# Pacing of the per-window row gathers on the Pool queue in phase 2, with a running count of the row-landing increments

A Trainium2 kernel in raw Bass, reviewed for correctness before it was run.

## The reference

~~~python
import numpy as np
import jax
import jax.numpy as jnp
def _softmax(x, axis=-1):
    return jax.nn.softmax(x, axis=axis)
def _gelu(x):
    return jax.nn.gelu(x, approximate=True)
def _silu(x):
    return jax.nn.silu(x)
def _sigmoid(x):
    return jax.nn.sigmoid(x)
def _layernorm(x, axis=-1, eps=1e-05):
    m = jnp.mean(x, axis=axis, keepdims=True)
    v = jnp.var(x, axis=axis, keepdims=True)
    return (x - m) / jnp.sqrt(v + eps)
def _scatter_add(tgt, idx, src, axis=0):
    return tgt.at[idx].add(src)
def _segment_sum(src, seg, n):
    return jax.ops.segment_sum(src, seg, n)
kernel_name = 'mk_gnn_ffn_d1_gnn_r8_e13afb'
def setup_inputs(seed: int=0):
    np.random.seed(seed)
    _w = jnp.asarray
    def _rec_inputs():
        import jax
        import jax.numpy as jnp
        _gk = jax.random.key(seed)
        x = -0.0001126 + 1 * jax.random.normal(jax.random.fold_in(_gk, 1), (3750, 256), jnp.float32)
        _s = jax.random.randint(jax.random.fold_in(_gk, 2), (60000,), 0, 3750, jnp.int32)
        _d = jax.random.randint(jax.random.fold_in(_gk, 3), (60000,), 0, 3750, jnp.int32)
        _loop = jnp.arange(3750, dtype=jnp.int32)
        src = jnp.concatenate([_s, _d, _loop])
        dst = jnp.concatenate([_d, _s, _loop])
        _o = jnp.argsort(dst, stable=True)
        src = src[_o]
        dst = dst[_o]
        edge_type_8 = jax.random.randint(jax.random.fold_in(_gk, 12), (123750,), 0, 8, jnp.int32)
        return (x, src, dst, edge_type_8)
    x, src, dst, edge_type_8 = _rec_inputs()
    def _L0_gnn_setup():
        import jax, jax.numpy as jnp
        import numpy as np
        N_NODES = 3750
        N_EDGES = 60000
        IN_FEAT = 256
        OUT_FEAT = 256
        N_RELS = 8
        N_HEADS = 4
        HEAD_DIM = OUT_FEAT // N_HEADS
        LEAKY_SLOPE = 0.2
        key = jax.random.key(seed)
        ks = jax.random.split(key, 8)
        inputs = jax.random.normal(ks[0], (N_NODES, IN_FEAT), dtype=jnp.float32)
        conv_weights = jax.random.normal(ks[1], (N_RELS, N_HEADS, IN_FEAT, HEAD_DIM), dtype=jnp.float32) * (1.0 / np.sqrt(IN_FEAT))
        attn_l = jax.random.normal(ks[2], (N_RELS, N_HEADS, HEAD_DIM), dtype=jnp.float32) * 0.1
        attn_r = jax.random.normal(ks[3], (N_RELS, N_HEADS, HEAD_DIM), dtype=jnp.float32) * 0.1
        h_bias = jax.random.normal(ks[4], (OUT_FEAT,), dtype=jnp.float32) * 0.02
        edge_src = jax.random.randint(ks[5], (N_EDGES,), 0, N_NODES, dtype=jnp.int32)
        edge_dst = jax.random.randint(ks[6], (N_EDGES,), 0, N_NODES, dtype=jnp.int32)
        edge_type = jax.random.randint(ks[7], (N_EDGES,), 0, N_RELS, dtype=jnp.int32)
        return {'inputs': inputs, 'conv_weights': conv_weights, 'attn_l': attn_l, 'attn_r': attn_r, 'h_bias': h_bias, 'edge_src': edge_src, 'edge_dst': edge_dst, 'edge_type': edge_type}
    _L0_gnn_all = _L0_gnn_setup()
    _L0_gnn_in = {k: v for k, v in _L0_gnn_all.items() if k in ('conv_weights', 'attn_l', 'attn_r', 'h_bias')}
    del _L0_gnn_all
    def _L0_ffn_setup():
        import jax, jax.numpy as jnp
        import numpy as np
        B, T, D, H, E = (16, 512, 256, 512, 8)
        key = jax.random.key(seed)
        ks = jax.random.split(key, 5)
        x = jax.random.normal(ks[0], (B, T, D), dtype=jnp.float32)
        gate_w = jax.random.normal(ks[1], (D, E), dtype=jnp.float32) * 0.02
        gate_b = jnp.zeros((E,), dtype=jnp.float32)
        W1 = jax.random.normal(ks[2], (E, D, H), dtype=jnp.float32) * 0.02
        b1 = jnp.zeros((E, H), dtype=jnp.float32)
        W2 = jax.random.normal(ks[3], (E, H, D), dtype=jnp.float32) * 0.02
        b2 = jnp.zeros((E, D), dtype=jnp.float32)
        return {'x': x, 'gate_w': gate_w, 'gate_b': gate_b, 'W1': W1, 'b1': b1, 'W2': W2, 'b2': b2}
    _L0_ffn_all = _L0_ffn_setup()
    _L0_ffn_in = {k: v for k, v in _L0_ffn_all.items() if k in ('gate_w', 'gate_b', 'W1', 'b1', 'W2', 'b2')}
    del _L0_ffn_all
    return {'x': x, 'src': src, 'dst': dst, 'edge_type_8': edge_type_8, 'L0_gnn_conv_weights': _L0_gnn_in['conv_weights'], 'L0_gnn_attn_l': _L0_gnn_in['attn_l'], 'L0_gnn_attn_r': _L0_gnn_in['attn_r'], 'L0_gnn_h_bias': _L0_gnn_in['h_bias'], 'L0_ffn_gate_w': _L0_ffn_in['gate_w'], 'L0_ffn_gate_b': _L0_ffn_in['gate_b'], 'L0_ffn_W1': _L0_ffn_in['W1'], 'L0_ffn_b1': _L0_ffn_in['b1'], 'L0_ffn_W2': _L0_ffn_in['W2'], 'L0_ffn_b2': _L0_ffn_in['b2']}
def reference(x, src, dst, edge_type_8, L0_gnn_conv_weights, L0_gnn_attn_l, L0_gnn_attn_r, L0_gnn_h_bias, L0_ffn_gate_w, L0_ffn_gate_b, L0_ffn_W1, L0_ffn_b1, L0_ffn_W2, L0_ffn_b2):
    import jax
    import jax.numpy as jnp
    def _L0_gnn_ref(inputs, conv_weights, attn_l, attn_r, h_bias, edge_src, edge_dst, edge_type):
        import jax, jax.numpy as jnp
        import numpy as np
        N_NODES = 3750
        N_EDGES = 60000
        IN_FEAT = 256
        OUT_FEAT = 256
        N_RELS = 8
        N_HEADS = 4
        HEAD_DIM = OUT_FEAT // N_HEADS
        LEAKY_SLOPE = 0.2
        feat_all = jnp.einsum('ni,rhid->rnhd', inputs, conv_weights)
        feat_src_e = feat_all[edge_type, edge_src]
        feat_dst_e = feat_all[edge_type, edge_dst]
        el = jnp.sum(feat_src_e * attn_l[edge_type], axis=-1)
        er = jnp.sum(feat_dst_e * attn_r[edge_type], axis=-1)
        e = jax.nn.leaky_relu(el + er, negative_slope=LEAKY_SLOPE)
        m = jax.ops.segment_max(e, edge_dst, num_segments=N_NODES)
        ex = jnp.exp(e - m[edge_dst])
        denom = jax.ops.segment_sum(ex, edge_dst, num_segments=N_NODES)
        alpha = ex / denom[edge_dst]
        h = jax.ops.segment_sum(alpha[..., None] * feat_src_e, edge_dst, num_segments=N_NODES)
        h = h.reshape(N_NODES, OUT_FEAT) + h_bias
        return h
    def _L0_ffn_ref(x, gate_w, gate_b, W1, b1, W2, b2):
        import jax, jax.numpy as jnp
        import numpy as np
        B, T, D, H, E = (16, 512, 256, 512, 8)
        Bb, Tt, Dd = x.shape
        Ee = gate_w.shape[1]
        xf = x.reshape(-1, Dd)
        N = xf.shape[0]
        logits = xf @ gate_w + gate_b
        probs = jax.nn.softmax(logits, axis=-1)
        top2_vals, top2_idx = jax.lax.top_k(probs, 2)
        cw = jnp.zeros((N, Ee), dtype=xf.dtype).at[jnp.arange(N)[:, None], top2_idx].add(top2_vals)
        def step(acc, params):
            w1, bb1, w2, bb2, we = params
            h = jax.nn.gelu(xf @ w1 + bb1, approximate=False)
            y = h @ w2 + bb2
            return (acc + we[:, None] * y, None)
        out, _ = jax.lax.scan(step, jnp.zeros_like(xf), (W1, b1, W2, b2, cw.T))
        return out.reshape(Bb, Tt, Dd)
    x = x + _L0_gnn_ref(_layernorm(x, axis=-1), L0_gnn_conv_weights, L0_gnn_attn_l, L0_gnn_attn_r, L0_gnn_h_bias, src, dst, edge_type_8)
    x = x + _L0_ffn_ref(_layernorm(x, axis=-1)[None], L0_ffn_gate_w, L0_ffn_gate_b, L0_ffn_W1, L0_ffn_b1, L0_ffn_W2, L0_ffn_b2)[0]
    return x
_drawn_inputs = setup_inputs
def setup_inputs(seed=0):
    import zlib
    import numpy as np
    out = dict(_drawn_inputs(seed))
    spreads = {'L0_ffn_gate_b': (0.0, 0.432), 'L0_ffn_b1': (0.0, 0.8), 'L0_ffn_b2': (0.0, 0.323)}
    factors = {'L0_gnn_h_bias': 2.984, 'L0_ffn_W1': 2.937, 'L0_ffn_W2': 2.762}
    for name, (base, spread) in spreads.items():
        noise = np.random.default_rng([zlib.crc32(name.encode()), seed]).standard_normal(out[name].shape)
        drawn = base * np.exp(spread * noise) if base else spread * noise
        out[name] = jnp.asarray(drawn.astype(out[name].dtype))
    for name, factor in factors.items():
        out[name] = (out[name] * factor).astype(out[name].dtype)
    return out
~~~

## The kernel before

This version passed the check below.

Parts that the change does not touch are left out, as marked.

~~~python
from contextlib import ExitStack
import concourse.bass as bass
from concourse import mybir
ALU = mybir.AluOpType
ACT = mybir.ActivationFunctionType
F32 = mybir.dt.float32
I32 = mybir.dt.int32
U32 = mybir.dt.uint32
BF16 = mybir.dt.bfloat16
AX_X = mybir.AxisListType.X
P = 128
SLOTS = 8
STATIC = 5
PAIRED = 4
CHUNK = 64
BIN = 63
SEARCH = 198
MASKED = -1.0e30
EPS = 1e-5
SLOPE = 0.2
class Steps:
    def __init__(self, eng, sem, base=0):
# ... lines 23 to 26 left out
    def wait(self, back=0):
        if self.n - back > 0 or not isinstance(self.base, int):
            self.eng.wait_ge(self.sem, self.base + (self.n - back))
def bc(ap, axis, n):
# ... lines 31 to 48 left out
def rsqrt_column_steps(nc, st, y, v, h, t):
# ... lines 50 to 53 left out
    for _ in range(2):
# ... lines 55 to 61 left out
        st.wait()
def shift_steps(nc, st, out, block, diff, half, bits, width):
    src, bufs = block, (half, block, out)
    for i, by in enumerate((4, 2, 1)):
        n = width + by - 1
# ... lines 67 to 74 left out
def build(nc, x, src, dst, etype, conv, attn_l, attn_r, h_bias, gate_w, gate_b, W1, b1, W2, b2, out):
    N, D = x.shape
    E = src.shape[0]
    R, H, _, HD = conv.shape
    NE, _, HID = W1.shape
    KD, KH = D // P, HID // P
    HC = HD + 1
    AGG = H * HC
    ROW = AGG + H
    TN = 125
    T = N // TN
    J = N // TN
    EJ = E // TN
    W = -(-N // P)
    LAST = N - (W - 1) * P
    NF = E // SEARCH
    BW = CHUNK + SLOTS
    NB = E // SLOTS + 2
    NB += -NB % 16
    GN = NB * SLOTS + BW
    NBINS = BIN + 1
    assert TN * T == N and TN * EJ == E and EJ % SEARCH == 0 and D == H * HD and R * H == 32
    table = nc.dram_tensor("table", (N * R, ROW), F32).ap()
    node_tab = nc.dram_tensor("node_tab", (N, D + R * H), F32).ap()
    first_d = nc.dram_tensor("first_d", (NF,), F32).ap()
    edge_row = nc.dram_tensor("edge_row", (GN,), F32)
    blocks = nc.dram_tensor("blocks", (NB, BW), F32).ap()
    start_d = nc.dram_tensor("start_d", (N + 1,), F32).ap()
    ranked = nc.dram_tensor("ranked", (W * P, 4), I32).ap()
    nb_d = nc.dram_tensor("nb_d", (W, 2), I32).ap()
    ctx = ExitStack()
    def sem(name):
        return ctx.enter_context(nc.semaphore(name))
    with ctx:
        def sb(name, shape, dt=F32, stack=ctx):
            return stack.enter_context(nc.sbuf_tensor(name, shape, dt))
# ... lines 111 to 118 left out
def phase1(nc, sb, sem, env):
# ... lines 120 to 124 left out
    N, D, E, R, H, HD, KD, HC, AGG, ROW, TN, T, J, EJ, W, NF, BW, NB, GN, NBINS = (env[k] for k in (
        "N", "D", "E", "R", "H", "HD", "KD", "HC", "AGG", "ROW", "TN", "T", "J", "EJ", "W", "NF", "BW", "NB", "GN",
        "NBINS"))
    RH = R * H
    FEAT = R * D
    BANK = 512
    FB = FEAT // BANK
    RB = BANK // D
    GT = 10
    SPLIT = 8
    PAD = W * P - N
    JD = 16
    ctx = ExitStack()
    with ctx:
# ... lines 139 to 189 left out
        dchunk = wide[0:TN, 0:J * SEARCH].bitcast(I32).rearrange("p (j e) -> p j e", j=J)
        blk, half, diff = (wide[:, i * W * BW:(i + 1) * W * BW].rearrange("p (w k) -> p w k", w=W) for i in range(3))
        seek_a = t("seek_a", [TN, NF])
        signs = t("signs", [TN, J - JD])
# ... lines 194 to 199 left out
        feat_ps = [ctx.enter_context(nc.psum_tensor(f"feat_ps{b}", [P, BANK], F32)) for b in range(FB)]
        score_ps = ctx.enter_context(nc.psum_tensor("score_ps", [P, BANK], F32))
        tr_ps = [ctx.enter_context(nc.psum_tensor(f"tr_ps{i}", [P, BANK], F32)) for i in range(2)]
        off_ps = ctx.enter_context(nc.psum_tensor("off_ps", [P, BANK], F32))
# ... lines 204 to 304 left out
        def _(dve):
# ... lines 306 to 403 left out
            dve.wait_ge(blk_in, 16 * W)
            rows_f = half[:, :, 0:CHUNK]
            shift_steps(nc, st, rows_f, blk, diff, half, [bit_f[:, i, :] for i in range(3)], CHUNK)
            go(v.tensor_copy(idx_all[:], rows_f))
            low = blk[:, :, 0:CHUNK].bitcast(I32)
# ... lines 409 to 415 left out
        def _(act):
# ... lines 417 to 425 left out
            def transposed(i, par):
                act.wait_ge(tr_ok, i + 1)
                if not isinstance(i, int) or i >= 2:
                    act.wait_ge(score_ok, i - 1)
                a.copy(xnT[par][:], tr_ps[par][:, 0:KD * TN].rearrange("p (k n) -> p k n", k=KD)).then_inc(xnT_ok, 1)
            def evacuate(i, par, pair, ahead):
                if ahead > 1:
                    normalize(i + 2, par)
                if not isinstance(i, int) or i >= 2:
                    act.wait_ge(stored[par], 16 * pair)
                for b in range(FB):
# ... lines 437 to 470 left out
        def _(pe):
            m = nc.tensor
            def transposes(i, par):
                pe.wait_ge(xn_ok, i + 1)
                if not isinstance(i, int) or i >= 2:
                    pe.wait_ge(xnT_ok, i - 1)
                for k in range(KD):
# ... lines 478 to 480 left out
            def products(i, par, ahead=True):
                pe.wait_ge(xnT_ok, i + 1)
                for b in range(FB):
                    if b == FB // 2 and ahead:
                        transposes(i + 1, 1 - par)
                    if not isinstance(i, int) or i >= 1:
                        pe.wait_ge(feat_free[b], i)
                    for k in range(KD):
# ... lines 489 to 491 left out
            def node_scores(i, par):
                if not isinstance(i, int) or i >= 1:
                    pe.wait_ge(score_free, i)
                pe.wait_ge(wa_ok, 1)
# ... lines 496 to 498 left out
                last.then_inc(score_ok, 1)
            def tiles(lo, hi):
                with pe.Fori(lo, hi) as pair:
                    for par in range(2):
                        products(pair * 2 + par, par)
# ... lines 504 to 522 left out
def phase2(nc, sb, sem, env):
# ... lines 524 to 527 left out
    N, D, E, R, H, HD, HC, AGG, ROW, W, LAST, BW, NE, HID, KD, KH = (env[k] for k in (
        "N", "D", "E", "R", "H", "HD", "HC", "AGG", "ROW", "W", "LAST", "BW", "NE", "HID", "KD", "KH"))
    RH = R * H
    R1 = R + 1
    HALF = SLOTS // 2
    STEP = 2
    NS = STATIC * SLOTS
    LANES = 3
    ACT_LO, ACT_HI = 21, 32
    S1 = SLOTS + 1
    PAIRS = NE // 2
    assert PAIRED == 4 and STATIC == 5 and W % 2 == 0
    N_FRONT, N_EX, N_BEGIN, N_POST, N_GATE, N_MIX = 6, 18, 5, 16, 11, 1 + NE
    N_XFRONT, N_XEX, N_CHUNK = 7, 7, 25
    rows = [sb(f"rows{i}", [P, NS, ROW]) for i in range(2)]
    xrows = sb("xrows", [P, SLOTS, ROW])
    w1 = sb("w1", [P, NE, KD, HID])
# ... lines 545 to 548 left out
    gb = sb("gb", [P, NE])
    idx_st = [sb(f"idx_st{i}", [P, NS + 1], U32) for i in range(2)]
    idx_x = [sb(f"idx_x{i}", [P, CHUNK - NS], U32) for i in range(2)]
    xres = [sb(f"xres{i}", [P, D]) for i in range(2)]
    node_row = [sb(f"node_row{i}", [P, D + RH]) for i in range(2)]
    xo = [sb(f"xo{i}", [P, D]) for i in range(2)]
    oid = [sb(f"oid{i}", [P, 1], U32) for i in range(2)]
    typ_cur = [sb(f"typ_cur{i}", [P, CHUNK]) for i in range(2)]
    hot9 = sb("hot9", [P, NS, R1])
    er_hot = sb("er_hot", [P, NS, H, R1])
    score = sb("score", [P, NS, H])
    ebuf, diff, th, den, rden, ex = (sb(n, [P, H, NS]) for n in ("ebuf", "e_diff", "th", "den", "rden", "ex"))
    xebuf, xdiff, xth, xden, xrden, xex = (sb(n, [P, H, S1]) for n in ("xebuf", "xdiff", "xth", "xden", "xrden",
                                                                       "xex"))
    m_win = [sb(f"m_win{i}", [P, H]) for i in range(2)]
    m_new = sb("m_new", [P, H])
    acc = sb("acc", [P, H, HC])
    acc_f = acc[:].rearrange("p h c -> p (h c)")
    r4 = sb("r4", [P, H])
    valid = [sb(f"valid{i}", [P, 1]) for i in range(2)]
    hn = sb("hn", [P, D])
    st6 = sb("st6", [P, 6])
    mv2 = sb("mv2", [P, 2])
    varp = sb("varp", [P, 1])
    rstd2 = sb("rstd2", [P, 1])
    hcol = sb("hcol", [P, 1])
    tmp1 = sb("tmp1", [P, 1])
    z = sb("z", [P, D])
    zT = sb("zT", [P, KD, P])
    hT = [sb(f"hT{i}", [P, KH, P]) for i in range(2)]
    lg = sb("lg", [P, NE])
    mx8 = sb("mx8", [P, NE])
    ix8 = sb("ix8", [P, NE], U32)
    ixf = sb("ixf", [P, 2])
    nm = sb("nm", [P, 1])
    gth = sb("gth", [P, NE])
    gden = sb("gden", [P, NE])
    gp = sb("gp", [P, NE])
    gsum = sb("gsum", [P, 1])
    gmask = sb("gmask", [P, NE])
    cw = sb("cw", [P, NE])
    cwT = sb("cwT", [NE, P])
    coff = [sb(f"coff{i}", [P, 1]) for i in range(2)]
    xst = sb("xst", [P, 1])
    xst_i = sb("xst_i", [P, 1], I32)
    xblk = sb("xblk", [P, 1], U32)
    xbit_i = sb("xbit_i", [P, 3], I32)
    xbit = sb("xbit", [P, 3, 1])
    xraw = sb("xraw", [P, 1, BW])
    xhalf = sb("xhalf", [P, 1, BW])
    xby = sb("xby", [P, 1, BW])
    xidx_f = sb("xidx_f", [P, 1, CHUNK])
    xidx = sb("xidx", [P, CHUNK], U32)
    xlow = sb("xlow", [P, CHUNK], I32)
    xdeg = sb("xdeg", [P, 1])
    xmask = sb("xmask", [P, CHUNK])
    def bank(name):
        return env["ctx"].enter_context(nc.psum_tensor(name, [P, 512], F32))
    hid_ps = [bank(f"hid_ps{i}") for i in range(2)]
    y_ps = [bank(f"y_ps{i}") for i in range(2)]
    gate_ps, zt_ps = bank("gate_ps"), bank("zt_ps")
    fold_ps = env["ctx"].enter_context(nc.psum_tensor("fold_ps", [P, 1024], F32))
    lanes = fold_ps[:, 0:LANES * AGG].rearrange("p (k c) -> p k c", k=LANES)
    at = LANES * AGG
    ex_ps = fold_ps[:, at:at + H * NS].rearrange("p (h k) -> p h k", h=H)
    at += H * NS
    er9 = [fold_ps[:, at + i * H * R1:at + (i + 1) * H * R1].rearrange("p (h r) -> p h r", h=H) for i in range(2)]
    assert at + 2 * H * R1 <= 1024
    b2_ps = zt_ps[:, 256:256 + D]
    cwt_ps = gate_ps[0:NE, 128:256]
    w_in, w_in2, const_in = sem("w_in"), sem("w_in2"), sem("const_in")
    const_ok = sem("const_ok")
    idx_staged = sem("idx_staged")
    xidx_staged = sem("xidx_staged")
    row_landed = [[sem(f"row_landed{i}_{k}") for k in range(PAIRED)] for i in range(2)]
    xrow_landed = sem("xrow_landed")
    last_ready = sem("last_ready")
    xrows_ready = sem("xrows_ready")
    cleared = sem("cleared")
    node_landed = [sem(f"node_landed{i}") for i in range(2)]
    diff_ok, th_ok, den_ok = sem("diff_ok"), sem("th_ok"), sem("den_ok")
    xdiff_ok, xth_ok, xden_ok = sem("xdiff_ok"), sem("xth_ok"), sem("xden_ok")
    act_weighed = sem("act_weighed")
    freed = sem("freed")
    acc_ok = sem("acc_ok")
    xfolded = sem("xfolded")
    z_ok, ztr_ok, zT_ok = sem("z_ok"), sem("ztr_ok"), sem("zT_ok")
    logit_ok, gate_in, gth_ok, gden_ok, cw_ok, cwt_ok, cwT_ok, b2_ok = (sem(n) for n in (
        "logit_ok", "gate_in", "gth_ok", "gden_ok", "cw_ok", "cwt_ok", "cwT_ok", "b2_ok"))
    hid_ok, gelu_ok, w2_ok = sem("hid_ok"), sem("gelu_ok"), sem("w2_ok")
    out_ok, out_done = sem("out_ok"), [sem(f"out_done{i}") for i in range(2)]
    pool_passed, dve_passed = sem("pool_passed"), sem("dve_passed")
    clear_step = sem("clear_step")
    xblk_ok, xblk_in, xidx_ok = sem("xblk_ok"), sem("xblk_in"), sem("xidx_ok")
    (front_step, ex_step, begin_step, post_step, gate_step, mix_step, chunk_step, stage_step) = (
        sem(n) for n in ("front_step", "ex_step", "begin_step", "post_step", "gate_step", "mix_step",
                         "chunk_step", "stage_step"))
    xfront_step, xex_step = sem("xfront_step"), sem("xex_step")
    def after(eng, s, value):
        if not isinstance(value, int) or value > 0:
            eng.wait_ge(s, value)
    def windows(eng, window):
        for w in range(2):
            window(w, w, 0)
        with eng.Fori(1, W // 2) as j:
            for par in range(2):
                window(j * 2 + par, par, j)
    def within(w):
        return nc.s_assert_within(w, 2, W - 1, skip_runtime_bounds_check_because="the If around it bounds it")
    def next_window(eng, act_on, w, par, half):
        if isinstance(w, int) or par == 0:
            act_on(w + 1, 1 - par, half + par)
        else:
            with eng.If(w < W - 1):
                act_on(within(w + 1), 1 - par, half + par)
    def alone(eng, passed):
        eng.sem_inc(passed, 1)
    class Batches:
        def __init__(self, eng, name):
            self.eng = eng
            self.total = eng.alloc_register(f"{name}_total")
            eng.reg_mov(self.total, 0)
        def enter(self, w):
            more = self.eng.value_load(nb_row[0:1, bass.ds(w * 2, 1)], min_val=0, max_val=E // SLOTS + 1 - STATIC)
            return more + STATIC, (0 if isinstance(w, int) and w == 0 else self.eng.snap(self.total, min_val=0))
        def leave(self, w, nb, g):
            self.eng.reg_mov(self.total, (nb - STATIC) + g)
    def further_batches(eng, nb, batch, chunk):
        def chain(s, c, left):
            if s == SLOTS:
                return
            with eng.If(left > s):
                batch(s, c * SLOTS + s if not isinstance(c, int) else s, c)
                chain(s + 1, c, left)
        chain(STATIC, 0, nb)
        with eng.If(nb > SLOTS):
            with eng.Fori(1, (nb + (SLOTS - 1)) >> 3) as c:
                chunk(c)
                chain(0, c, nb - c * SLOTS)
    block = env["ctx"].enter_context(nc.Block())
    @block.sync
    def _(sp):
        w1_v = W1.rearrange("e (k p) n -> p e k n", p=P)
        w2_v = W2.rearrange("e (k p) n -> p e k n", p=P)
        for e in range(NE):
            sp.dma_start(w1[:, e], w1_v[:, e]).then_inc(w_in, 16)
            sp.dma_start(w2[:, e], w2_v[:, e]).then_inc(w_in2, 16)
        bt = Batches(sp, "sp")
        xuses = sp.alloc_register("xuses")
        uses = [sp.alloc_register(f"uses{i}") for i in range(2)]
        for reg in [xuses] + uses:
            sp.reg_mov(reg, 0)
        def relay(use, landed, degree, limits, slots, ready):
            sp.reg_add(use, use, 16 * HALF)
            for limit in limits:
                with sp.If(degree > limit):
                    sp.reg_add(use, use, 16 * slots)
            sp.wait_ge(landed, sp.snap(use, min_val=16 * HALF))
            sp.sem_inc(ready, 1)
        def degree_of(w):
            return sp.value_load(nb_row[0:1, bass.ds(w * 2 + 1, 1)], min_val=0, max_val=E)
        def last_static(w, par, half):
            relay(uses[par], row_landed[par][PAIRED - 1], degree_of(w), range(NS - 3 * HALF, NS, STEP), STEP,
                  last_ready)
        def window(w, par, half):
            nb, g = bt.enter(w)
            next_window(sp, last_static, w, par, half)
            degree = degree_of(w)
            def batch(s, i, c):
                relay(xuses, xrow_landed, degree, [i * SLOTS + HALF], HALF, xrows_ready)
            further_batches(sp, nb, batch, lambda c: None)
            bt.leave(w, nb, g)
        last_static(0, 0, 0)
        windows(sp, window)
    @block.gpsimd
    def _(pool):
        q = nc.gpsimd
        bt = Batches(pool, "pool")
        chunks = pool.alloc_register("pool_chunks")
        pool.reg_mov(chunks, 0)
        def gather(buf, landed, idx, slots, col=0):
            for k in slots:
                q.indirect_dma_start(buf[:, k, :], None, table,
                                     bass.IndirectOffsetOnAxis(idx[:, col + k:col + k + 1], 0)
                                     ).then_inc(landed, 16)
        def scatter(v, par, n=P):
            pool.wait_ge(out_ok, v + 1)
            alone(pool, pool_passed)
            q.indirect_dma_start(out, bass.IndirectOffsetOnAxis(oid[par][0:n, :], 0), xo[par][0:n, :],
                                 None).then_inc(out_done[par], 16)
        def static_rows(w, par, half):
            degree = pool.value_load(nb_row[0:1, bass.ds(w * 2 + 1, 1)], min_val=0, max_val=E)
            pool.wait_ge(idx_staged, w + 1)
            after(pool, begin_step, (w - 1) * N_BEGIN)
            alone(pool, pool_passed)
            q.indirect_dma_start(node_row[par][:], None, node_tab,
                                 bass.IndirectOffsetOnAxis(idx_st[par][:, NS:NS + 1], 0)
                                 ).then_inc(node_landed[par], 16)
            for s in range(PAIRED):
                if not isinstance(w, int) or w >= 2:
                    pool.wait_ge(freed, (w - 2) * PAIRED + (s + 1))
                    alone(pool, pool_passed)
                lo = s * SLOTS
                gather(rows[par], row_landed[par][s], idx_st[par], range(lo, lo + (HALF if s == 3 else SLOTS)))
            if isinstance(w, int):
                pool.wait_ge(cleared, 1)
            def more(lo):
                if lo < NS:
                    with pool.If(degree > lo):
                        gather(rows[par], row_landed[par][PAIRED - 1], idx_st[par], range(lo, lo + STEP))
                        more(lo + STEP)
            more(NS - 3 * HALF)
        def window(w, par, half):
            next_window(pool, static_rows, w, par, half)
            if not isinstance(w, int) or w >= 2:
                scatter(w - 2, par)
            nb, g = bt.enter(w)
            degree = pool.value_load(nb_row[0:1, bass.ds(w * 2 + 1, 1)], min_val=0, max_val=E)
            pool.wait_ge(xidx_staged, w + 1)
            alone(pool, pool_passed)
            def batch(s, i, c):
                pool.wait_ge(xfolded, g + (i - STATIC + 1))
                alone(pool, pool_passed)
                idx, lo = (idx_x[par], (s - STATIC) * SLOTS) if isinstance(c, int) else (xidx, s * SLOTS)
                gather(xrows, xrow_landed, idx, range(HALF), lo)
                with pool.If(degree > i * SLOTS + HALF):
                    gather(xrows, xrow_landed, idx, range(HALF, SLOTS), lo)
            def chunk(c):
                pool.reg_add(chunks, chunks, 1)
                n = pool.snap(chunks, min_val=1)
                pool.wait_ge(xblk_ok, n)
                alone(pool, pool_passed)
                q.indirect_dma_start(xraw[:, 0, :], None, blocks,
                                     bass.IndirectOffsetOnAxis(xblk[:], 0)).then_inc(xblk_in, 16)
                pool.wait_ge(xidx_ok, n)
            further_batches(pool, nb, batch, chunk)
            bt.leave(w, nb, g)
        static_rows(0, 0, 0)
        windows(pool, window)
        scatter(W - 2, 0)
        scatter(W - 1, 1, LAST)
        for i in range(2):
            pool.wait_ge(out_done[i], 16 * (W // 2))
    @block.vector
    def _(dve):
        v = nc.vector
        bt = Batches(dve, "dve")
        chunks = dve.alloc_register("dve_chunks")
        dve.reg_mov(chunks, 0)
        def begin(w, par, half):
            st = Steps(dve, begin_step, w * N_BEGIN)
            dve.wait_ge(node_landed[par], (half + 1) * 16)
            st.did(v.tensor_copy(er9[par][:, :, 0:R].rearrange("p h r -> p r h"),
                                 node_row[par][:, D:D + RH].rearrange("p (r h) -> p r h", r=R)))
            st.did(v.tensor_copy(xres[par][:], node_row[par][:, 0:D]))
            st.did(v.memset(coff[par][:], 0.0))
            st.did(v.tensor_copy(typ_cur[par][:], typ_all[:, bass.ds(w, 1), :].rearrange("p o k -> p (o k)")))
            st.did(v.tensor_scalar(valid[par][:], rank_sb[:, bass.ds(w, 1), 2], 0.0, None, ALU.is_gt))
            st.wait()
            assert st.n == N_BEGIN
        def scores(st, par, n, col, el, landed, out_e):
            hot, eh, sc = hot9[:, 0:n], er_hot[:, 0:n], score[:, 0:n]
            st.did(v.tensor_tensor(hot, bc(typ_cur[par][:, col], 2, R1), bc(slot_id[:, 0:R1], 1, n), ALU.is_equal))
            st.wait()
            st.did(v.tensor_tensor(eh, bc(er9[par], 1, n), bc(hot, 2, H), ALU.mult))
            st.wait()
            st.did(v.tensor_reduce(sc, eh, AX_X, ALU.add))
            st.wait()
            landed()
            st.did(v.tensor_tensor(sc, sc, el, ALU.add))
            st.wait()
            st.did(v.scalar_tensor_tensor(out=out_e.rearrange("p h k -> p k h"), in0=sc, scalar=SLOPE, in1=sc,
                                          op0=ALU.mult, op1=ALU.max))
            st.wait()
        def front(w, par, half):
            st = Steps(dve, front_step, w * N_FRONT)
            def landed():
                for s in range(PAIRED - 1):
                    dve.wait_ge(row_landed[par][s], (half + 1) * (16 * SLOTS))
                dve.wait_ge(last_ready, w + 1)
            scores(st, par, NS, slice(0, NS), rows[par][:, :, AGG:ROW], landed, ebuf[:])
            st.did(v.tensor_reduce(m_win[par][:], ebuf[:], AX_X, ALU.max))
            st.wait()
            v.tensor_tensor(diff[:], ebuf[:], bc(m_win[par][:], 2, NS), ALU.subtract).then_inc(diff_ok, 1)
            dve.wait_ge(diff_ok, w + 1)
            alone(dve, dve_passed)
            assert st.n == N_FRONT
        def exps(w):
            st = Steps(dve, ex_step, w * N_EX)
            dve.wait_ge(den_ok, w + 1)
            st.did(v.reciprocal(rden[:], den[:]))
            st.wait()
            st.did(v.tensor_scalar(ex[:], rden[:], 2.0, -1.0, ALU.mult, ALU.add))
            st.did(v.tensor_scalar(ex_ps, rden[:], 2.0, -1.0, ALU.mult, ALU.add))
            st.wait()
            return st
        def weighted(par, lo, hi, out=None):
            r = rows[par][:, lo:hi, 0:AGG].rearrange("p k (h c) -> p k h c", h=H)
            o = r if out is None else out.rearrange("p k (h c) -> p k h c", h=H)
            return v.tensor_tensor(o, r, bc(ex_ps[:, :, lo:hi].rearrange("p h k -> p k h"), 3, HC), ALU.mult)
        def add(par, lo, n=LANES):
            return v.tensor_tensor(lanes[:, 0:n], rows[par][:, lo:lo + n, 0:AGG], lanes[:, 0:n], ALU.add)
        def weigh_all(w, par, st, gate, between):
            st.did(weighted(par, 0, LANES, lanes))
            st.did(weighted(par, LANES, 12))
            for _ in range(2):
                next(gate, None)
            st.did(weighted(par, 12, ACT_LO))
            degree = dve.value_load(nb_row[0:1, bass.ds(w * 2 + 1, 1)], min_val=0, max_val=E)
            for _ in range(3):
                next(gate, None)
            st.wait()
            alone(dve, dve_passed)
            with dve.If(degree > PAIRED * SLOTS):
                weighted(par, PAIRED * SLOTS, NS)
                dve.drain()
                for lo, n in ((32, 3), (35, 3), (38, 2)):
                    add(par, lo, n)
                    dve.drain()
            for lo in (3, 6):
                st.did(add(par, lo))
                st.wait()
            dve.sem_inc(freed, 1)
            for _ in gate:
                pass
            for lo in (9, 12, 15):
                st.did(add(par, lo))
                st.wait()
            dve.sem_inc(freed, 1)
            st.did(add(par, 18))
            between()
            dve.wait_ge(act_weighed, w + 1)
            st.wait()
            st.did(add(par, 21))
            st.wait()
            dve.sem_inc(freed, 1)
            for lo in (24, 27):
                st.did(add(par, lo))
                st.wait()
            st.did(add(par, 30, 2))
            st.wait()
            dve.sem_inc(freed, 1)
            st.did(v.tensor_copy(acc_f, lanes[:, 0]))
            st.wait()
            st.did(v.tensor_tensor(acc_f, acc_f, lanes[:, 1], ALU.add))
            st.wait()
            assert st.n == N_EX, st.n
            v.tensor_tensor(acc_f, acc_f, lanes[:, 2], ALU.add).then_inc(acc_ok, 1)
        def take(w):
            dve.wait_ge(acc_ok, w + 1)
            alone(dve, dve_passed)
        def further(j, par, col):
            st = Steps(dve, xfront_step, j * N_XFRONT + 1)
            st.wait()
            scores(st, par, SLOTS, col, xrows[:, :, AGG:ROW], lambda: dve.wait_ge(xrows_ready, j + 1),
                   xebuf[:, :, 0:SLOTS])
            st.did(v.tensor_reduce(m_new[:], xebuf[:], AX_X, ALU.max))
            st.wait()
            v.tensor_tensor(xdiff[:], xebuf[:], bc(m_new[:], 2, S1), ALU.subtract).then_inc(xdiff_ok, 1)
            dve.wait_ge(xdiff_ok, j + 1)
            st.did(v.tensor_copy(xebuf[:, :, SLOTS], m_new[:]))
            assert st.n == N_XFRONT
            st = Steps(dve, xex_step, j * N_XEX + 1)
            dve.wait_ge(xden_ok, j + 1)
            st.did(v.reciprocal(xrden[:], xden[:]))
            st.wait()
            st.did(v.tensor_scalar(xex[:], xrden[:], 2.0, -1.0, ALU.mult, ALU.add))
            st.wait()
            r = xrows[:, :, 0:AGG].rearrange("p k (h c) -> p k h c", h=H)
            st.did(v.tensor_tensor(r, r, bc(xex[:, :, 0:SLOTS].rearrange("p h k -> p k h"), 3, HC), ALU.mult))
            st.wait()
            st.did(v.tensor_tensor(acc[:], acc[:], bc(xex[:, :, SLOTS], 2, HC), ALU.mult))
            for n in (4, 2, 1):
                st.did(v.tensor_tensor(xrows[:, 0:n, 0:AGG], xrows[:, 0:n, 0:AGG], xrows[:, n:2 * n, 0:AGG], ALU.add))
                st.wait()
            assert st.n == N_XEX
            v.tensor_tensor(acc[:], acc[:], xrows[:, 0, 0:AGG].rearrange("p (h c) -> p h c", h=H), ALU.add
                            ).then_inc(xfolded, 1)
            dve.wait_ge(xfolded, j + 2)
            alone(dve, dve_passed)
        def post(w, par, half):
            st = Steps(dve, post_step, w * N_POST)
            st.did(v.reciprocal(r4[:], acc[:, :, HD]))
# ... lines 932 to 934 left out
            st.wait()
            after(dve, out_done[par], half * 16)
            st.did(v.scalar_tensor_tensor(out=xo[par][:], in0=hn[:], scalar=valid[par][:, 0:1], in1=xres[par][:],
                                          op0=ALU.mult, op1=ALU.add))
            st.wait()
            st.did(v.bn_stats(st6[:], xo[par][:]))
            st.wait()
            alone(dve, dve_passed)
            st.did(v.bn_aggr(mv2[:], st6[:]))
            st.wait()
# ... lines 945 to 949 left out
        def gate_in_steps(u):
# ... lines 951 to 953 left out
            st.wait()
            alone(dve, dve_passed)
            st.did(v.max(mx8[:], lg[:]))
            st.wait()
            v.tensor_scalar(nm[:], mx8[:, 0:1], -0.5, None, ALU.mult).then_inc(gate_in, 1)
            alone(dve, dve_passed)
            st.did(v.max_index(ix8[:], mx8[:], lg[:]))
            st.wait()
# ... lines 962 to 1004 left out
        def further_chunk(w, par):
            n = dve.snap(chunks, min_val=0)
            dve.reg_add(chunks, chunks, 1)
            st = Steps(dve, chunk_step, n * N_CHUNK)
            def go(ins):
# ... lines 1010 to 1032 left out
            dve.sem_inc(xidx_ok, 1)
        def window(w, par, half):
            u, upar = w - 1, 1 - par
            ffn = not isinstance(w, int) or w > 0
            if ffn:
                gate = gate_in_steps(u)
            st = exps(w)
            kept = {}
            def first_mix():
                kept["counts"] = bt.enter(w)
                if ffn:
                    kept["mix"] = mix_start(u, upar)
                    mix(u, upar, 0, kept["mix"])
            weigh_all(w, par, st, gate_out_steps(u, gate) if ffn else iter(()), first_mix)
            nb, g = kept["counts"]
            if ffn:
                xo_st = kept["mix"]
                mix(u, upar, 1, xo_st)
            next_window(dve, prepare, w, par, half)
            take(w)
            with dve.If(nb > STATIC):
# ... lines 1054 to 1056 left out
                with dve.Fori(STATIC, nb) as i:
                    with dve.If(6 < (SLOTS - 1) - (i & (SLOTS - 1))):
                        further_chunk(w, par)
                    further(i - STATIC + g, par, bass.ds((i & (SLOTS - 1)) * SLOTS, SLOTS))
            post(w, par, half)
            if ffn:
                mix(u, upar, 2, xo_st)
                mix(u, upar, 3, xo_st)
                finish(u, upar, xo_st)
            bt.leave(w, nb, g)
        def prepare(w, par, half):
            begin(w, par, half)
            front(w, par, half)
        for s in (xfront_step, xex_step):
            dve.sem_inc(s, 1)
        dve.sem_inc(xfolded, 1)
        v.memset(rows[0][:, NS - 3 * HALF:NS, :], 0.0).then_inc(clear_step, 1)
        v.memset(rows[1][:, NS - 3 * HALF:NS, :], 0.0).then_inc(clear_step, 1)
        v.memset(xrows[:, HALF:SLOTS, :], 0.0).then_inc(clear_step, 1)
        dve.wait_ge(clear_step, 3)
        dve.sem_inc(cleared, 1)
# ... lines 1078 to 1091 left out
    def _(act):
        a = nc.scalar
        def stage(w, par):
            a.copy(idx_st[par][:, 0:NS], idx_all[:, bass.ds(w, 1), 0:NS].rearrange("p o k -> p (o k)")
                   ).then_inc(stage_step, 1)
            act.wait_ge(stage_step, w + 1)
            a.copy(idx_st[par][:, NS:NS + 1],
                   rank_sb[:, bass.ds(w, 1), 0]).then_inc(idx_staged, 1)
        def xstage(w, par):
            a.copy(idx_x[par][:], idx_all[:, bass.ds(w, 1), NS:CHUNK].rearrange("p o k -> p (o k)")
                   ).then_inc(xidx_staged, 1)
        stage(0, 0)
# ... lines 1104 to 1112 left out
        def den_of(n, d, d_ok, t, t_ok, out, out_ok):
# ... lines 1114 to 1116 left out
            a.activation(out[:], t[:], ACT.Copy, bias=1.0, scale=-1.0).then_inc(out_ok, 1)
        def den_of_window(w, par, half):
            den_of(w, diff, diff_ok, th, th_ok, den, den_ok)
        def z_in(u):
# ... lines 1121 to 1127 left out
        def gelu(u, e, n=P):
            act.wait_ge(hid_ok, u * NE + e + 1)
            after(act, w2_ok, u * NE + e - 1)
            for m in range(KH):
                a.activation(hT[e % 2][:, m, 0:n], hid_ps[e % 2][:, m * P:m * P + n], ACT.Gelu,
                             bias=b1t[:, e, m:m + 1]).then_inc(gelu_ok, 1)
        def weigh(w, par, lo, hi):
            if lo == ACT_LO:
                act.wait_ge(ex_step, w * N_EX + 2)
            for k in range(lo, hi):
                for h in range(H):
                    r = rows[par][:, k, h * HC:(h + 1) * HC]
                    last = a.activation(r, r, ACT.Copy, scale=ex[:, h, k:k + 1])
            if hi == ACT_HI:
                last.then_inc(act_weighed, 1)
        def cwt_in(u):
            act.wait_ge(cwt_ok, u + 1)
            a.copy(cwT[:], cwt_ps).then_inc(cwT_ok, 1)
        def window(w, par, half):
            ffn = not isinstance(w, int) or w > 0
            u = w - 1
            if ffn:
# ... lines 1150 to 1159 left out
                for e in range(4, 6):
                    gelu(u, e)
            else:
                weigh(w, par, ACT_LO, ACT_HI)
            nb, g = bt.enter(w)
            next_window(act, den_of_window, w, par, half)
            if isinstance(w, int):
                stage(w + 3, 1 - par)
            else:
                with act.If(w < W - 3):
                    stage(within(w + 3), 1 - par)
            with act.If(nb > STATIC):
                with act.Fori(STATIC, nb) as i:
                    den_of(i - STATIC + g, xdiff, xdiff_ok, xth, xth_ok, xden, xden_ok)
            if isinstance(w, int):
                xstage(w + 2, par)
            else:
                with act.If(w < W - 2):
                    xstage(within(w + 2), par)
# ... lines 1179 to 1194 left out
    def _(pe):
# ... lines 1196 to 1212 left out
        def second(u, p, n=P):
            if p >= 2:
                pe.wait_ge(mix_step, u * N_MIX + 2 * p - 1)
            elif not isinstance(u, int) or u > 0:
                pe.wait_ge(mix_step, (u - 1) * N_MIX + 2 * p + 7)
            for e in (2 * p, 2 * p + 1):
# ... lines 1219 to 1226 left out
        def b2_term(u):
            pe.wait_ge(cwT_ok, u + 1)
            t.matmul(b2_ps, cwT[:], b2s[:], start=True, stop=True).then_inc(b2_ok, 1)
        def window(w, par, half):
            ffn = not isinstance(w, int) or w > 0
            u = w - 1
            if ffn:
# ... lines 1234 to 1261 left out
_INS = ['x', 'src', 'dst', 'edge_type_8', 'L0_gnn_conv_weights', 'L0_gnn_attn_l', 'L0_gnn_attn_r', 'L0_gnn_h_bias',
        'L0_ffn_gate_w', 'L0_ffn_gate_b', 'L0_ffn_W1', 'L0_ffn_b1', 'L0_ffn_W2', 'L0_ffn_b2']
def kernel(**inputs):
# ... lines 1265 to 1270 left out
    for name in _INS:
        a = _np.ascontiguousarray(inputs[name])
        arrays[f"in_{name}_dram"] = a
        args.append(nc.dram_tensor(f"in_{name}_dram", a.shape, _mybir.dt.from_np(a.dtype), kind="ExternalInput").ap())
    args.append(nc.dram_tensor("out_dram", (3750, 256), _mybir.dt.float32, kind="ExternalOutput").ap())
# ... lines 1276 to 1279 left out
~~~

## The change

The change throttles the indirect row gathers that Pool issues for each window, so that a window's 28 to 40 gathers no longer pile up on the queue at once. Gathers go out in pairs of `STEP`, and before each pair after a window's first Pool waits on `row_landed`, which is meant to leave at most one gather of the preceding pair outstanding. For the last group, whose size depends on the window's degree, the per-parity registers `issued` record how far the semaphore has been driven. The consumers on DVE and SP keep their existing whole-group waits.

~~~diff
--- before.py
+++ after.py
@@ -725,8 +725,11 @@
         q = nc.gpsimd
         bt = Batches(pool, "pool")
         chunks = pool.alloc_register("pool_chunks")
         pool.reg_mov(chunks, 0)
+        issued = [pool.alloc_register(f"issued{i}") for i in range(2)]
+        for reg in issued:
+            pool.reg_mov(reg, 0)
         def gather(buf, landed, idx, slots, col=0):
             for k in slots:
                 q.indirect_dma_start(buf[:, k, :], None, table,
                                      bass.IndirectOffsetOnAxis(idx[:, col + k:col + k + 1], 0)
@@ -743,22 +746,37 @@
             alone(pool, pool_passed)
             q.indirect_dma_start(node_row[par][:], None, node_tab,
                                  bass.IndirectOffsetOnAxis(idx_st[par][:, NS:NS + 1], 0)
                                  ).then_inc(node_landed[par], 16)
+            before = half * (16 * SLOTS)
+            tail = 0 if isinstance(w, int) else pool.snap(issued[par], min_val=16)
+            def landed_one(s, n):
+                pool.wait_ge(row_landed[par][s], (tail if s == PAIRED - 1 else before) + 16 * n)
+                alone(pool, pool_passed)
+            previous = None
             for s in range(PAIRED):
                 if not isinstance(w, int) or w >= 2:
                     pool.wait_ge(freed, (w - 2) * PAIRED + (s + 1))
                     alone(pool, pool_passed)
-                lo = s * SLOTS
-                gather(rows[par], row_landed[par][s], idx_st[par], range(lo, lo + (HALF if s == 3 else SLOTS)))
+                lo, n = s * SLOTS, HALF if s == PAIRED - 1 else SLOTS
+                for k in range(0, n, STEP):
+                    if k:
+                        landed_one(s, k - STEP + 1)
+                    elif previous is not None:
+                        landed_one(*previous)
+                    gather(rows[par], row_landed[par][s], idx_st[par], range(lo + k, lo + k + STEP))
+                previous = s, n - STEP + 1
             if isinstance(w, int):
                 pool.wait_ge(cleared, 1)
-            def more(lo):
+            pool.reg_add(issued[par], issued[par], 16 * HALF)
+            def more(lo, previous):
                 if lo < NS:
                     with pool.If(degree > lo):
+                        landed_one(*previous)
+                        pool.reg_add(issued[par], issued[par], 16 * STEP)
                         gather(rows[par], row_landed[par][PAIRED - 1], idx_st[par], range(lo, lo + STEP))
-                        more(lo + STEP)
-            more(NS - 3 * HALF)
+                        more(lo + STEP, (PAIRED - 1, lo - (PAIRED - 1) * SLOTS + 1))
+            more(NS - 3 * HALF, previous)
         def window(w, par, half):
             next_window(pool, static_rows, w, par, half)
             if not isinstance(w, int) or w >= 2:
                 scatter(w - 2, par)
~~~

## The check

The check is the build for the chip, then a run in the instruction-level simulator with its race detector on. The run must end, and the outputs must be finite and agree with the reference within bounds. The ways it can end:

A. it passes
B. a data race: two accesses to the same memory (SBUF, PSUM or DRAM) that nothing orders, a PSUM bank conflict among them
C. a semaphore race: a wait that different increments can meet, or an increment or clear that is not ordered with a wait and can change what the wait sees
D. deadlock or hang: instructions wait on each other for ever, whether the build finds the cycle, the simulator stops, or the run times out
E. NaN or inf turns up in an output or on the way
F. wrong values: finite, but they differ from the reference by more than the check allows
G. a read of memory that was never written or still holds another tile's data, or an access out of bounds
H. the build refuses the kernel: no space, an operand or instruction that the hardware rules do not allow, or a check of the builder such as low-precision accumulation
I. the chip stops the program with an error

## The review, before the run

**Least trusted: `landed_one` against increments in flight.** The new wait is `pool.wait_ge(row_landed[par][s], (tail if s == PAIRED - 1 else before) + 16 * n)`.

Trace `static_rows(0, 0, 0)`. With s=0 and k=0, gathers 0 and 1 go out, each with `.then_inc(landed, 16)` on `row_landed[0][0]`. At k=2 the call is `landed_one(0, 1)`, which waits for 16 while 32 is in flight. At k=4 it waits for 48 with 64 issued, and at k=6 for 80 with 96 issued. The handover to the next group waits for 112 of 128.

Every wait therefore asks for one increment fewer than was issued. Nothing orders the last two gathers with each other, so either can supply the missing 16. The Trainium skill's DMA page says 16 engines finish independently, that transfers on one queue are not completion-ordered, and that two DMAs sharing a semaphore can fill a count between them. The wait does not identify which gather landed.

The rest of the visible code avoids this shape:
- DVE waits for the full `(half + 1) * (16 * SLOTS)`.
- SP's `relay` waits for everything issued on the last group.
- `out_done`, `node_landed` and `row_landed` are split by parity, so each visible wait covers all outstanding increments.

No data is read on the strength of the new wait, so values do not suffer. A detector that checks semaphore waits should still object at the first one, in window 0.

**Counts for groups 0 to 2.** Each use adds 8·16 = 128. `before = half * (16 * SLOTS)` equals the earlier uses of that parity, because `next_window` passes `half + par`. This is correct.

**Counts for the last group.** `issued` gains 64 per window plus 32 per taken branch. SP's `relay` uses the same arithmetic over `range(28, 40, 2)`. `tail` is snapped before the `reg_add`, and `further_chunk` already uses a snapped value after its register moves on. From window 3 the targets are correct.

**Window 2.** `window(1, 1, 0)` calls `static_rows(2, 0, 1)` with a Python int, so `tail` is 0 although window 0 already raised `row_landed[0][3]` by at least 64. The early waits on that group pass on old counts, and the pacing is weak there. It cannot block or corrupt anything. `issued[0]` is still advanced, so window 4 is correct.

**Deadlock.** Each target is at most the issued total minus 16: 48 of 64 before the first `more`, then 80 of 96, and so on up to 208 of 224. Pool waits only on transfers it has already queued, and these need no other engine. The `freed` waits keep their values and order. No cycle appears.

**Data races and buffers.** `rows[par]` is rewritten under the same `freed` thresholds as before. Slots 28 to 39 still follow `pool.wait_ge(cleared, 1)` in the integer windows. Index columns `lo + k` to `lo + k + 1` cover the same 28 or more slots once each. The change only adds ordering.

**Uninitialised reads and bounds.** Destinations, offsets and shapes are unchanged. SP and DVE still wait for complete groups before the rows are read.

**Build limits.** There are two more registers, one snap per call, and waits on register sums like those already present. `pool_passed` gains at most 19 increments per window, 570 over 30 windows. `min_val=16` is true from window 3, where at least 64 has been issued.

**Numerics.** There is no arithmetic change.

The remaining route to a pass is a detector that treats completions on one Pool queue as ordered. The parity splits in the earlier code speak against that.

Chances: A 19%, B 2%, C 71%, D 3%, E 0.5%, F 1%, G 0.5%, H 2.5%, I 0.5%.

Forecast: C.

## The result

The version failed with a semaphore race.

~~~text
SemaphoreRace: Pool (I-2565) waits for semaphore $163 row_landed0_0 >= 16, which can be met by Pool (I-2560) (incremented it to 16) and also by Pool (I-2563) (incremented it to 32): on hardware the wait may pass after either.
~~~

## The repair

A later version passed the same check. Against the failing version:

~~~diff
--- before.py
+++ after.py
@@ -614,19 +614,19 @@
     at += H * NS
     er9 = [fold_ps[:, at + i * H * R1:at + (i + 1) * H * R1].rearrange("p (h r) -> p h r", h=H) for i in range(2)]
     assert at + 2 * H * R1 <= 1024
     b2_ps = zt_ps[:, 256:256 + D]
     cwt_ps = gate_ps[0:NE, 128:256]
     w_in, w_in2, const_in = sem("w_in"), sem("w_in2"), sem("const_in")
     const_ok = sem("const_ok")
     idx_staged = sem("idx_staged")
     xidx_staged = sem("xidx_staged")
-    row_landed = [[sem(f"row_landed{i}_{k}") for k in range(PAIRED)] for i in range(2)]
+    row_landed = [[[sem(f"row_landed{i}_{k}_{lane}") for lane in range(2)] for k in range(PAIRED)] for i in range(2)]
     xrow_landed = sem("xrow_landed")
     last_ready = sem("last_ready")
     xrows_ready = sem("xrows_ready")
     cleared = sem("cleared")
     node_landed = [sem(f"node_landed{i}") for i in range(2)]
     diff_ok, th_ok, den_ok = sem("diff_ok"), sem("th_ok"), sem("den_ok")
     xdiff_ok, xth_ok, xden_ok = sem("xdiff_ok"), sem("xth_ok"), sem("xden_ok")
     act_weighed = sem("act_weighed")
     freed = sem("freed")
@@ -693,35 +693,37 @@
         for e in range(NE):
             sp.dma_start(w1[:, e], w1_v[:, e]).then_inc(w_in, 16)
             sp.dma_start(w2[:, e], w2_v[:, e]).then_inc(w_in2, 16)
         bt = Batches(sp, "sp")
         xuses = sp.alloc_register("xuses")
         uses = [sp.alloc_register(f"uses{i}") for i in range(2)]
         for reg in [xuses] + uses:
             sp.reg_mov(reg, 0)
         def relay(use, landed, degree, limits, slots, ready):
-            sp.reg_add(use, use, 16 * HALF)
+            sp.reg_add(use, use, 16 * HALF // len(landed))
             for limit in limits:
                 with sp.If(degree > limit):
-                    sp.reg_add(use, use, 16 * slots)
-            sp.wait_ge(landed, sp.snap(use, min_val=16 * HALF))
+                    sp.reg_add(use, use, 16 * slots // len(landed))
+            due = sp.snap(use, min_val=8 * HALF)
+            for lane in landed:
+                sp.wait_ge(lane, due)
             sp.sem_inc(ready, 1)
         def degree_of(w):
             return sp.value_load(nb_row[0:1, bass.ds(w * 2 + 1, 1)], min_val=0, max_val=E)
         def last_static(w, par, half):
             relay(uses[par], row_landed[par][PAIRED - 1], degree_of(w), range(NS - 3 * HALF, NS, STEP), STEP,
                   last_ready)
         def window(w, par, half):
             nb, g = bt.enter(w)
             next_window(sp, last_static, w, par, half)
             degree = degree_of(w)
             def batch(s, i, c):
-                relay(xuses, xrow_landed, degree, [i * SLOTS + HALF], HALF, xrows_ready)
+                relay(xuses, [xrow_landed], degree, [i * SLOTS + HALF], HALF, xrows_ready)
             further_batches(sp, nb, batch, lambda c: None)
             bt.leave(w, nb, g)
         last_static(0, 0, 0)
         windows(sp, window)
     @block.gpsimd
     def _(pool):
         q = nc.gpsimd
         bt = Batches(pool, "pool")
         chunks = pool.alloc_register("pool_chunks")
@@ -741,47 +743,45 @@
                                  None).then_inc(out_done[par], 16)
         def static_rows(w, par, half):
             degree = pool.value_load(nb_row[0:1, bass.ds(w * 2 + 1, 1)], min_val=0, max_val=E)
             pool.wait_ge(idx_staged, w + 1)
             after(pool, begin_step, (w - 1) * N_BEGIN)
             alone(pool, pool_passed)
             q.indirect_dma_start(node_row[par][:], None, node_tab,
                                  bass.IndirectOffsetOnAxis(idx_st[par][:, NS:NS + 1], 0)
                                  ).then_inc(node_landed[par], 16)
-            before = half * (16 * SLOTS)
             tail = 0 if isinstance(w, int) else pool.snap(issued[par], min_val=16)
-            def landed_one(s, n):
-                pool.wait_ge(row_landed[par][s], (tail if s == PAIRED - 1 else before) + 16 * n)
-                alone(pool, pool_passed)
-            previous = None
+            def two(s, k, wait):
+                for lane in range(2):
+                    if wait is not None:
+                        pool.wait_ge(row_landed[par][wait[0]][lane],
+                                     (tail if wait[0] == PAIRED - 1 else half * (8 * SLOTS)) + 16 * wait[1])
+                        alone(pool, pool_passed)
+                    gather(rows[par], row_landed[par][s][lane], idx_st[par], [s * SLOTS + k + lane])
+            wait = None
             for s in range(PAIRED):
                 if not isinstance(w, int) or w >= 2:
                     pool.wait_ge(freed, (w - 2) * PAIRED + (s + 1))
                     alone(pool, pool_passed)
-                lo, n = s * SLOTS, HALF if s == PAIRED - 1 else SLOTS
-                for k in range(0, n, STEP):
-                    if k:
-                        landed_one(s, k - STEP + 1)
-                    elif previous is not None:
-                        landed_one(*previous)
-                    gather(rows[par], row_landed[par][s], idx_st[par], range(lo + k, lo + k + STEP))
-                previous = s, n - STEP + 1
+                n = HALF if s == PAIRED - 1 else SLOTS
+                for k in range(0, n, 2):
+                    two(s, k, wait)
+                    wait = s, k // 2 + 1
             if isinstance(w, int):
                 pool.wait_ge(cleared, 1)
-            pool.reg_add(issued[par], issued[par], 16 * HALF)
-            def more(lo, previous):
-                if lo < NS:
-                    with pool.If(degree > lo):
-                        landed_one(*previous)
-                        pool.reg_add(issued[par], issued[par], 16 * STEP)
-                        gather(rows[par], row_landed[par][PAIRED - 1], idx_st[par], range(lo, lo + STEP))
-                        more(lo + STEP, (PAIRED - 1, lo - (PAIRED - 1) * SLOTS + 1))
-            more(NS - 3 * HALF, previous)
+            pool.reg_add(issued[par], issued[par], 8 * HALF)
+            def more(k, wait):
+                if k < 2 * SLOTS:
+                    with pool.If(degree > (PAIRED - 1) * SLOTS + k):
+                        pool.reg_add(issued[par], issued[par], 16)
+                        two(PAIRED - 1, k, wait)
+                        more(k + 2, (PAIRED - 1, k // 2 + 1))
+            more(HALF, wait)
         def window(w, par, half):
             next_window(pool, static_rows, w, par, half)
             if not isinstance(w, int) or w >= 2:
                 scatter(w - 2, par)
             nb, g = bt.enter(w)
             degree = pool.value_load(nb_row[0:1, bass.ds(w * 2 + 1, 1)], min_val=0, max_val=E)
             pool.wait_ge(xidx_staged, w + 1)
             alone(pool, pool_passed)
             def batch(s, i, c):
@@ -836,19 +836,20 @@
             st.did(v.tensor_tensor(sc, sc, el, ALU.add))
             st.wait()
             st.did(v.scalar_tensor_tensor(out=out_e.rearrange("p h k -> p k h"), in0=sc, scalar=SLOPE, in1=sc,
                                           op0=ALU.mult, op1=ALU.max))
             st.wait()
         def front(w, par, half):
             st = Steps(dve, front_step, w * N_FRONT)
             def landed():
                 for s in range(PAIRED - 1):
-                    dve.wait_ge(row_landed[par][s], (half + 1) * (16 * SLOTS))
+                    for lane in range(2):
+                        dve.wait_ge(row_landed[par][s][lane], (half + 1) * (8 * SLOTS))
                 dve.wait_ge(last_ready, w + 1)
             scores(st, par, NS, slice(0, NS), rows[par][:, :, AGG:ROW], landed, ebuf[:])
             st.did(v.tensor_reduce(m_win[par][:], ebuf[:], AX_X, ALU.max))
             st.wait()
             v.tensor_tensor(diff[:], ebuf[:], bc(m_win[par][:], 2, NS), ALU.subtract).then_inc(diff_ok, 1)
             dve.wait_ge(diff_ok, w + 1)
             alone(dve, dve_passed)
             assert st.n == N_FRONT
         def exps(w):
~~~

## Why

**The fault.** The change adds waits on semaphores that several gathers have in flight, and each wait asks for less than was issued:

`pool.wait_ge(row_landed[par][s], (tail if s == PAIRED - 1 else before) + 16 * n)`

The tool reports a wait for `row_landed0_0 >= 16`. For parity 0 and group 0 the target is `half * 128 + 16 * n`. It equals 16 only for `half` 0 and `n` 1, so this is window 0, `s = 0`, `k = 2`.

The order of events there:
- At `k = 0`, `gather(..., range(0, 2))` issues two indirect DMAs. Both carry `.then_inc(landed, 16)` on the same semaphore.
- At `k = 2`, `landed_one(0, 1)` waits for 16 while 32 is in flight.
- Either gather may finish first, so either can meet the wait. The simulator saw one bring the count to 16 (I-2560) and the other to 32 (I-2563), and says that "on hardware the wait may pass after either".

The rest of the chain has the same shape: 48 of 64, 80 of 96, then 112 of 128 at the handover to group 1. Because earlier waits can leave a gather outstanding, more than two can compete for a later target. The run stopped at the first wait, so the later ones were not reported.

The version before passed. Its visible waits on `row_landed` ask for the whole group, for example DVE's `(half + 1) * (16 * SLOTS)`. Every increment is needed for that, so order does not matter.

**What the repair does.** It splits each `row_landed` semaphore into two lanes. In `two`, each gather after a window's first pair first waits on its own lane (at a handover, that lane of the preceding group), then goes out on that lane of its own group:

`pool.wait_ge(row_landed[par][wait[0]][lane], ... + 16 * wait[1])`

At `k = 2`, lane 0 has had only gather 0 issued, and the wait is for 16. Lane 1 is the same with gather 1. Before group 1, each lane of group 0 has four gathers issued and the wait is for 64. In the last group the first `more` waits for `tail + 32`, after two gathers on each lane. Apart from window 2, described below, each target is the full count issued on its lane, so only one gather can meet it. This cures the ambiguity: passing such a wait names the gather that landed. It also tightens pacing from at most three row gathers meant to be in flight within a window to at most two.

**Lines that follow from the split.** They keep the totals right and do not remove the race themselves:
- DVE waits on both lanes for `(half + 1) * (8 * SLOTS)`.
- `relay` divides by `len(landed)` and waits on each lane.
- `issued` advances by `8 * HALF` and by 16 per taken branch.
- `more` now counts in `k` rather than `lo`, which is only a new form.
- `[xrow_landed]` keeps the further batches as they were, apart from a looser `min_val`.

**What is not settled.** Window 2 still gets `tail = 0`, because `window(1, 1, 0)` passes a Python int, although window 0 has already raised those semaphores. Its early waits on the last group pass on old counts. The repair leaves that in place and passed, so it is weak pacing and not this fault. A smaller repair, keeping one semaphore and waiting for both gathers of the preceding pair, would also make each target a full count, window 2 apart. It would leave none of the window's row gathers in flight between pairs and is not run.

## On a chip

The ambiguity is real on a chip: the Trainium skill's DMA page says that DMAs sharing a semaphore can fill a count together, so the wait could pass with neither gather fully landed. In the visible code nothing reads rows on the strength of these waits, and DVE and SP still wait for complete groups, so the harm would be looser pacing and not wrong data. That rests on the skill page and the code shown; no chip run is shown.

## The review in hindsight

The forecast was right, and the step that decided it was "waits for 16 while 32 is in flight". It set the new target beside the number of gathers issued at that point, and it picked out the wait in window 0 that the tool then named. Comparing that shape with the visible older waits, which cover every outstanding increment, turned a harmless-looking throttle into a likely detector error.

One statement is true but incomplete. "Nothing orders the last two gathers with each other, so either can supply the missing 16" names every candidate at the first wait on a group's semaphore, but not at the later ones. At `k = 4` the wait is for 48 of 64. The earlier wait let one or both of gathers 0 and 1 stay outstanding, so more than two gathers can compete there. This does not change the letter.

The observation on `tail` in window 2 also stood up: the repaired version keeps it and passes.

## What to carry to other kernels

When a change throttles DMAs by waiting on a shared semaphore, compare each wait target with the total issued on that semaphore by then. If the target is lower and the DMAs are not ordered with each other, several increments may be able to meet it, and the detector can reject that even when no data depends on the wait, as it did here. To keep some transfers in flight, give each in-flight slot its own semaphore and wait for that semaphore's full count, then adjust every other waiter to the new totals.
